# Pacing of the Pool engine's indirect gathers and scatters across the three message passes of the GNN kernel

A Trainium2 kernel in raw Bass, reviewed for correctness before it was run.

## The reference

~~~python
import numpy as np
import jax
import jax.numpy as jnp
def _softmax(x, axis=-1):
    return jax.nn.softmax(x, axis=axis)
def _gelu(x):
    return jax.nn.gelu(x, approximate=True)
def _silu(x):
    return jax.nn.silu(x)
def _sigmoid(x):
    return jax.nn.sigmoid(x)
def _layernorm(x, axis=-1, eps=1e-05):
    m = jnp.mean(x, axis=axis, keepdims=True)
    v = jnp.var(x, axis=axis, keepdims=True)
    return (x - m) / jnp.sqrt(v + eps)
def _scatter_add(tgt, idx, src, axis=0):
    return tgt.at[idx].add(src)
def _segment_sum(src, seg, n):
    return jax.ops.segment_sum(src, seg, n)
kernel_name = 'mk_gnn_resnorm_d2_gnn_r8_118ed0'
def setup_inputs(seed: int=0):
    np.random.seed(seed)
    _w = jnp.asarray
    def _rec_inputs():
        import jax
        import jax.numpy as jnp
        _gk = jax.random.key(seed)
        x = -0.0002117 + 1 * jax.random.normal(jax.random.fold_in(_gk, 1), (6250, 256), jnp.float32)
        _s = jax.random.randint(jax.random.fold_in(_gk, 2), (50000,), 0, 6250, jnp.int32)
        _d = jax.random.randint(jax.random.fold_in(_gk, 3), (50000,), 0, 6250, jnp.int32)
        _loop = jnp.arange(6250, dtype=jnp.int32)
        src = jnp.concatenate([_s, _d, _loop])
        dst = jnp.concatenate([_d, _s, _loop])
        _o = jnp.argsort(dst, stable=True)
        src = src[_o]
        dst = dst[_o]
        edge_weight = jax.random.uniform(jax.random.fold_in(_gk, 13), (106250,), jnp.float32, 0.0, 0.999998)
        edge_weight_n2 = jax.random.uniform(jax.random.fold_in(_gk, 14), (106250,), jnp.float32, 0.0, 0.999998)
        return (x, src, dst, edge_weight, edge_weight_n2)
    x, src, dst, edge_weight, edge_weight_n2 = _rec_inputs()
    def _L0_gnn_setup():
        import jax, jax.numpy as jnp
        import numpy as np
        N_NODES = 12500
        N_EDGES = 100000
        DIM = 256
        EPS = 1e-05
        key = jax.random.key(seed)
        ks = jax.random.split(key, 12)
        H = DIM
        s = 1.0 / np.sqrt(H)
        s2 = 1.0 / np.sqrt(2 * H)
        return {'feat': jax.random.normal(ks[0], (N_NODES, DIM), dtype=jnp.float32), 'src': jax.random.randint(ks[1], (N_EDGES,), 0, N_NODES, dtype=jnp.int32), 'dst': jax.random.randint(ks[2], (N_EDGES,), 0, N_NODES, dtype=jnp.int32), 'iw': jax.random.uniform(ks[3], (N_EDGES,), dtype=jnp.float32), 'ow': jax.random.uniform(ks[4], (N_EDGES,), dtype=jnp.float32), 'gamma': jnp.ones((DIM,), jnp.float32), 'beta': jnp.zeros((DIM,), jnp.float32), 'W_in': jax.random.uniform(ks[5], (H, H), jnp.float32, -s, s), 'b_in': jax.random.uniform(ks[6], (H,), jnp.float32, -s, s), 'W_out': jax.random.uniform(ks[7], (H, H), jnp.float32, -s, s), 'b_out': jax.random.uniform(ks[8], (H,), jnp.float32, -s, s), 'W_x2i': jax.random.uniform(ks[9], (2 * H, 2 * H), jnp.float32, -s2, s2), 'b_x2i': jax.random.uniform(ks[10], (2 * H,), jnp.float32, -s2, s2), 'W_h2h': jax.random.uniform(ks[11], (H, 2 * H), jnp.float32, -s, s)}
    _L0_gnn_all = _L0_gnn_setup()
    _L0_gnn_in = {k: v for k, v in _L0_gnn_all.items() if k in ('gamma', 'beta', 'W_in', 'b_in', 'W_out', 'b_out', 'W_x2i', 'b_x2i', 'W_h2h')}
    del _L0_gnn_all
    def _L1_gnn_setup():
        import jax, jax.numpy as jnp
        import numpy as np
        N = 12500
        E = 400000
        F_IN = 256
        F_OUT = 256
        def _spmm(edge_index, edge_weight, x, n):
            dst, src = (edge_index[0], edge_index[1])
            msg = edge_weight[:, None] * x[src]
            return jax.ops.segment_sum(msg, dst, num_segments=n)
        key = jax.random.key(seed)
        k1, k2, k3, k4, k5 = jax.random.split(key, 5)
        feature = jax.random.normal(k1, (N, F_IN), dtype=jnp.float32)
        edge_index = jax.random.randint(k2, (2, E), 0, N)
        edge_weight = jax.random.uniform(k3, (E,), dtype=jnp.float32)
        stdv = 1.0 / np.sqrt(F_OUT)
        weight = jax.random.uniform(k4, (F_IN, F_OUT), dtype=jnp.float32, minval=-stdv, maxval=stdv)
        bias = jax.random.uniform(k5, (F_OUT,), dtype=jnp.float32, minval=-stdv, maxval=stdv)
        return {'feature': feature, 'edge_weight': edge_weight, 'weight': weight, 'bias': bias, 'edge_index': edge_index, 'mode': 2}
    _L1_gnn_all = _L1_gnn_setup()
    _L1_gnn_in = {k: v for k, v in _L1_gnn_all.items() if k in ('weight', 'bias')}
    del _L1_gnn_all
    return {'x': x, 'src': src, 'dst': dst, 'edge_weight': edge_weight, 'edge_weight_n2': edge_weight_n2, 'L0_gnn_gamma': _L0_gnn_in['gamma'], 'L0_gnn_beta': _L0_gnn_in['beta'], 'L0_gnn_W_in': _L0_gnn_in['W_in'], 'L0_gnn_b_in': _L0_gnn_in['b_in'], 'L0_gnn_W_out': _L0_gnn_in['W_out'], 'L0_gnn_b_out': _L0_gnn_in['b_out'], 'L0_gnn_W_x2i': _L0_gnn_in['W_x2i'], 'L0_gnn_b_x2i': _L0_gnn_in['b_x2i'], 'L0_gnn_W_h2h': _L0_gnn_in['W_h2h'], 'L1_gnn_weight': _L1_gnn_in['weight'], 'L1_gnn_bias': _L1_gnn_in['bias']}
def reference(x, src, dst, edge_weight, edge_weight_n2, L0_gnn_gamma, L0_gnn_beta, L0_gnn_W_in, L0_gnn_b_in, L0_gnn_W_out, L0_gnn_b_out, L0_gnn_W_x2i, L0_gnn_b_x2i, L0_gnn_W_h2h, L1_gnn_weight, L1_gnn_bias):
    import jax
    import jax.numpy as jnp
    def _L0_gnn_ref(feat, src, dst, iw, ow, gamma, beta, W_in, b_in, W_out, b_out, W_x2i, b_x2i, W_h2h):
        import jax, jax.numpy as jnp
        import numpy as np
        N_NODES = 12500
        N_EDGES = 100000
        DIM = 256
        EPS = 1e-05
        N = feat.shape[0]
        num_steps = 1
        mean = jnp.mean(feat, axis=0)
        var = jnp.var(feat, axis=0)
        h = (feat - mean) * jax.lax.rsqrt(var + EPS) * gamma + beta
        for _ in range(num_steps):
            feat_in = h @ W_in + b_in
            feat_out = h @ W_out + b_out
            a_in = jax.ops.segment_sum(feat_in[src] * iw[:, None], dst, num_segments=N)
            a_out = jax.ops.segment_sum(feat_out[dst] * ow[:, None], src, num_segments=N)
            a = jnp.concatenate((a_in, a_out), axis=1)
            xi = a @ W_x2i + b_x2i
            hh = h @ W_h2h
            i_i, i_n = jnp.split(xi, 2, axis=1)
            h_i, h_n = jnp.split(hh, 2, axis=1)
            input_gate = jax.nn.sigmoid(i_i + h_i)
            new_gate = jnp.tanh(i_n + h_n)
            h = new_gate + input_gate * (h - new_gate)
        return h
    def _L1_gnn_ref(feature, edge_weight, weight, bias, edge_index, mode):
        import jax, jax.numpy as jnp
        import numpy as np
        N = 12500
        E = 400000
        F_IN = 256
        F_OUT = 256
        def _spmm(edge_index, edge_weight, x, n):
            dst, src = (edge_index[0], edge_index[1])
            msg = edge_weight[:, None] * x[src]
            return jax.ops.segment_sum(msg, dst, num_segments=n)
        if mode in (1, 2):
            feature = feature - jnp.mean(feature, axis=0, keepdims=True)
        if mode == 2:
            std = jnp.std(feature, axis=0, ddof=1) + 0.0001
            feature = feature / std
        support = _spmm(edge_index, edge_weight, feature, feature.shape[0])
        output = support @ weight
        return output + bias
    edge_index = jnp.stack([src, dst])
    x = _layernorm(x + _L0_gnn_ref(x, src, dst, edge_weight, edge_weight_n2, L0_gnn_gamma, L0_gnn_beta, L0_gnn_W_in, L0_gnn_b_in, L0_gnn_W_out, L0_gnn_b_out, L0_gnn_W_x2i, L0_gnn_b_x2i, L0_gnn_W_h2h), axis=-1)
    x = _layernorm(x + _L1_gnn_ref(x, edge_weight, L1_gnn_weight, L1_gnn_bias, edge_index, 2), axis=-1)
    return x
_drawn_inputs = setup_inputs
def setup_inputs(seed=0):
    import zlib
    import numpy as np
    out = dict(_drawn_inputs(seed))
    spreads = {'L0_gnn_gamma': (1.0, 0.2), 'L0_gnn_beta': (0.0, 0.1)}
    factors = {'L0_gnn_b_x2i': 8.0}
    for name, (base, spread) in spreads.items():
        noise = np.random.default_rng([zlib.crc32(name.encode()), seed]).standard_normal(out[name].shape)
        drawn = base * np.exp(spread * noise) if base else spread * noise
        out[name] = jnp.asarray(drawn.astype(out[name].dtype))
    for name, factor in factors.items():
        out[name] = (out[name] * factor).astype(out[name].dtype)
    return out
~~~

## The kernel before

This version passed the check below.

Parts that the change does not touch are left out, as marked.

~~~python
import concourse.bass as bass
import concourse.mybir as mybir
from contextlib import ExitStack
P = 128
N, D, E = 6250, 256, 106250
NT = -(-N // P)
NTP = NT + 1
FULL = N // P
TAIL = N - FULL * P
CPG = 4
GE = CPG * P
NG = -(-(E // GE + NT) // 8) * 8
NG_PLAIN = -(-(-(-E // GE)) // 8) * 8
NC = NG * CPG
NM = NG_PLAIN * CPG
NX = NC - NM
UR = 256
NU = E // UR + NT
RW = 4
SUMS = 258
MW = 260
MROWS = NG * GE
SPAN = 6
SPANS = FULL // SPAN
FIRST = 20
GATES = 3
RING = 4
LAST_ROWS = 8
LAST_HOTS = 6
LAST_SUMS = 4
PARTS = E // GE + NT
GATHERED = NG_PLAIN
FREED = GATHERED - LAST_ROWS
UNIT_BITS = 9
FIRST_END = E // GE
EPS = 1e-5
# ... lines 37 to 39 left out
ALU = mybir.AluOpType
ACT = mybir.ActivationFunctionType
AX = mybir.AxisListType
# ... lines 43 to 63 left out
def gnn_program(nc, x, src, dst, edge_weight, edge_weight_n2, gamma, beta, w_in, b_in, w_out, b_out,
                w_x2i, b_x2i, w_h2h, w_l1, b_l1, out):
    ctx = ExitStack()
    with ctx:
        def sb(name, shape, dt=F32):
            return ctx.enter_context(nc.sbuf_tensor(name, shape, dt))
        def dram(name, shape, dt=F32):
            return nc.dram_tensor(name, shape, dt, kind="Internal").ap()
        class Semaphores(dict):
            def __missing__(self, name):
                self[name] = ctx.enter_context(nc.semaphore(name))
                return self[name]
        S = Semaphores()
# ... lines 77 to 84 left out
        X_AT = RING * CPG * MW + 2 * NC
        COLUMNS_W = 4 * D + 7 * NC
# ... lines 87 to 111 left out
        slot_f, src_f, place = (columns[:, 4 * D + k * NC:4 * D + (k + 1) * NC] for k in range(3))
        slot, src_id = slot_f.bitcast(I32), src_f.bitcast(I32)
        raw_si, raw_di = area(0, [NC], I32), area(NC, [NC], I32)
        raw_place = slot_f
        raw = [area(2 * NC, [NC]), half_unit, area(X_AT - 2 * NC, [NC]), area(X_AT - NC, [NC])]
        carried = columns[:, 4 * D + 3 * NC:4 * D + 7 * NC].rearrange("p (c k) -> p c k", k=RW)
        BACK_W = 2 * CPG * PARTS
# ... lines 119 to 183 left out
        last_hot = [hot[:, k, :, :] for k in range(2)] + [area(hot_at + 2304 + k * GE, [CPG, P]) for k in range(LAST_HOTS - 2)]
        last_rows = arena[:, BACK_W:BACK_W + LAST_ROWS * CPG * D].rearrange("p (k c) -> p k c", k=LAST_ROWS)
        assert LAST_ROWS & LAST_ROWS - 1 == 0 and BACK_W <= 4 * D + NC and BACK_W + LAST_ROWS * CPG * D <= COLUMNS_W + 2048
        assert PARTS % (4 * RING) == 0 and PARTS <= NG
        slot_row = low_tab[0:1, 0:PARTS]
        parts_i, parts_n = (area(hot_at + 4928 + k * PARTS, [PARTS])[0:1, :] for k in range(2))
# ... lines 190 to 202 left out
        def bank(name, n=1):
            return ctx.enter_context(nc.psum_tensor(name, [P, n * 2 * D], F32))
# ... lines 205 to 215 left out
        PLAIN, ALL = NG_PLAIN // RING, NG // RING
        PAIRS = NU // 2
# ... lines 218 to 220 left out
        PACKED = NTP // 2
        LOW_BITS, WIN_BITS = 13, 6
        RANKED = 14
        CLEARED = 2 * NTP // 5
        BASES_T = 5
        LAST = PARTS
        LAST_TURNS = LAST // RING
        LOADS_W = 9 * 16
        STATS = FULL // 2 + 1
        SUMMED = FULL // (2 * RING)
        SQUARED = SUMMED + 1 + FULL // 4
        SHIFTS = SQUARED + 5
        XPAIRS = FULL // 2
        X_SHIFT = 1 + XPAIRS // RING
        PREP = RANKED
        BATCHES = -(-NT // RING)
        TURN_LAG, WEIGH_LAG, FINAL_LAG = 2, 3, 4
# ... lines 238 to 254 left out
        def _(sp):
# ... lines 256 to 279 left out
            sp.wait_ge(S["low_tabs"], 32)
            def x_load(q, s):
                sp.dma_start(xs[:, s, :].rearrange("p (t d) -> p t d", t=2),
                             x[2 * q * P:(2 * q + 2) * P, :].rearrange("(t p) d -> p t d", p=P)).then_inc(S[f"xs_loaded{s}"], 16)
            sp.dma_start(xt[0:TAIL, :], x[FULL * P:N, :]).then_inc(S["xt_loaded"], 16)
            for q in range(XPAIRS):
                need(sp, S["x_used"], q - RING + 1)
                x_load(q, q % RING)
            for q in range(XPAIRS):
                need(sp, S["x_used"], XPAIRS - RING + q + 1 if q < RING else 0)
                need(sp, S["x_sq_used"], q - RING + 1)
                x_load(q, q % RING)
            sp.wait_ge(S["const_made"], 1)
            sp.dma_start(const_rows.rearrange("(o k) n -> o (k n)", o=1), const_row.rearrange("p k n -> p (k n)")).then_inc(S["const_moved"], 16)
            sp.wait_ge(S["const_moved"], 16)
            def out_loads(g, s):
                need(sp, S["out_mm"], g - RING + 1)
                r = nc.sync.value_load(low_tab[0:1, bass.ds(g, 1)]).with_bounds(min_val=0, max_val=N - P)
                sp.dma_start(tab[:, s, :], x[bass.ds(r, P), :]).then_inc(S[f"out_load{s}"], 16)
            def out_turn(i, first=False):
                for s in range(RING):
                    out_loads(RING * i + s, s)
                    if first and s == 1:
                        sp.wait_ge(S["prep_mm"], 4)
                        sp.dma_start(cx, x[0:P, :]).then_inc(S["cx_loaded"], 16)
                        sp.wait_ge(S["slots_ready"], 1)
                        sp.dma_start(in_w_row.rearrange("p (k d) -> p k d", d=D),
                                     zeros[0:1, :, 0:D].broadcast_to([1, NTP * P // D, D])).then_inc(S["row_cleared"], 16)
                    if s == (3 if first else 2) and is_tile(i):
                        sp.wait_ge(S["c_h"], i + 1)
                        sp.wait_ge(S["c_turned"], i + 1)
                        if isinstance(i, int) and i + 1 == FULL:
                            sp.dma_start(cx[0:TAIL, :], x[FULL * P:N, :]).then_inc(S["cx_loaded"], 16)
                        elif is_tile(i + 1):
                            sp.dma_start(cx, x[bass.ds((i + 1) * P, P), :]).then_inc(S["cx_loaded"], 16)
                    if s == 3 and is_tile(i):
                        sp.wait_ge(S["c_sum"], i + 1)
                        sp.dma_start(gate_rows[bass.ds(i * P, P), :], cg).then_inc(S["c_stored"], 16)
            out_turn(0, first=True)
            for i in range(1, FULL - 1):
                out_turn(i)
            for i in range(FULL - 1, PLAIN):
                out_turn(i)
            with sp.If(general):
                with sp.Fori(PLAIN, ALL) as i:
                    for s in range(RING):
                        out_loads(RING * i + s, s)
            for k in range(RING):
                sp.wait_ge(S[f"sent{k}"], 16 * CPG * PLAIN)
            with sp.If(general):
                for k in range(RING):
                    sp.wait_ge(S[f"sent{k}"], 16 * CPG * ALL)
            def back_load(q, k):
                need(sp, S["back_mm"], 2 * (q - RING + 1))
                need(sp, S["back_kept"], 2 * (q - RING + 1))
                units = units_of(nc.sync, q)
                for u in range(2):
                    sp.dma_start(pair[:, k, 2 * u:2 * u + 2, :].rearrange("p j c -> p (j c)"),
                                 message_units[bass.ds(units[u], 1), :, :].rearrange("o p c -> p (o c)")).then_inc(S[f"back_load{k}"], 16)
            for k in range(RING):
                back_load(k, k)
            for i in range(1, PAIRS // RING):
                for k in range(RING):
                    back_load(RING * i + k, k)
            def gates_load(t, s):
                need(sp, S["gate_sums"], t - GATES + 1)
                need(sp, S["xn_made"], t - GATES + 1)
                sp.dma_start(gates_in[:, s, 0:3 * D], gate_rows[bass.ds(t * P, P), :]).then_inc(S[f"gates_load{s}"], 16)
                if isinstance(t, int) and t == FULL:
                    sp.dma_start(gates_in[0:TAIL, s, 3 * D:4 * D], x[FULL * P:N, :]).then_inc(S[f"gates_load{s}"], 16)
                else:
                    sp.dma_start(gates_in[:, s, 3 * D:4 * D], x[bass.ds(t * P, P), :]).then_inc(S[f"gates_load{s}"], 16)
            sp.wait_ge(S["w_turned"], 1)
            sp.dma_start(w1[:, :, :], w_l1.rearrange("(k p) n -> p k n", p=P)).then_inc(S["weights"], 16)
            sp.dma_start(b1_b[:, :], row_view(b_l1).broadcast_to([P, D])).then_inc(S["weights"], 16)
            sp.wait_ge(S["c_stored"], 16 * NT)
            sp.wait_ge(S["sums_done"], 1)
            sp.dma_start(const_b.rearrange("p k n -> p (k n)"),
                         const_rows.rearrange("(o k) n -> o (k n)", o=1).broadcast_to([P, 4 * D])).then_inc(S["const_moved"], 16)
            def x1_store(k, n=SPAN):
                sp.wait_ge(S["x1_made"], k * SPAN + n)
                sp.dma_start(x1_table[bass.ds(k * (SPAN * P), n * P), :].rearrange("(t p) d -> p t d", p=P),
                             node_c[:, bass.ds(k * SPAN, n), 0:D]).then_inc(S["x1_stored"], 16)
            for t in range(3 * SPAN):
                gates_load(t, t % GATES)
            with sp.Fori(3, SPANS) as i:
                for s in range(SPAN):
                    gates_load(SPAN * i + s, s % GATES)
                    if s == SPAN - 1:
                        x1_store(i - 3)
            gates_load(FULL, 0)
            for k in range(SPANS - 3, SPANS - 1):
                x1_store(k)
            x1_store(SPANS - 1, SPAN + 1)
            for g in range(GATHERED):
                sp.wait_ge(S[f"second_rows{g % LAST_ROWS}"], (g // LAST_ROWS + 1) * 16 * CPG)
                sp.sem_inc(S["second_landed"], 1)
                if 0 <= g - 3 < FREED:
                    done = nc.sync.value_load(free_row[0:1, g - 3:g - 2], min_val=1, max_val=LAST)
                    sp.wait_ge(S["second_mm"], done)
                    sp.sem_inc(S["second_freed"], 1)
            sp.wait_ge(S["result_stored0"], 16 * (BATCHES // 2 + 2))
            sp.wait_ge(S["result_stored1"], 16 * (BATCHES // 2))
        @block.gpsimd
        def _(pool):
            link = Chain(pool, S["constants"])
            nc.gpsimd.memset(ones[:, :], 1.0)
            link(nc.gpsimd.memset(ident[:, :], 0.0))
            link(nc.gpsimd.affine_select(out=ident[:, :], in_=ident[:, :], compare_op=ALU.not_equal, fill=1.0,
                                         base=0, pattern=[[-1, P]], channel_multiplier=1))
            link(nc.gpsimd.affine_select(out=upper[:, :], in_=ones[:, :], compare_op=ALU.is_gt, fill=0.0,
                                         base=0, pattern=[[1, P]], channel_multiplier=-1))
            nc.gpsimd.memset(zeros[:, :, :], 0.0)
            nc.gpsimd.memset(eps_c[:, :], EPS)
            nc.gpsimd.iota(iota[:, :], [[1, P]], base=0, channel_multiplier=0, allow_small_or_imprecise_dtypes=True)
            nc.gpsimd.iota(iota_u, [[UR, NU]], base=0, channel_multiplier=0, allow_small_or_imprecise_dtypes=True)
            nc.gpsimd.iota(pcol[:, :], [[0, 1]], base=0, channel_multiplier=1, allow_small_or_imprecise_dtypes=True)
            nc.gpsimd.iota(iota_w[:, :], [[1, NTP]], base=0, channel_multiplier=0,
                           allow_small_or_imprecise_dtypes=True).then_inc(S["constants"], 2)
            pool.wait_ge(S["flagged"], 1)
            general = nc.gpsimd.value_load(flag[0:1, 0:1], min_val=0, max_val=1)
            with pool.If(general):
                pool.wait_ge(S["re_cleared"], 16 * (NG // 16))
                with pool.Fori(0, NC // RING) as i:
                    pool.wait_ge(S["re_staged"], i + 1)
                    pool.sem_inc(S["may"], 1)
                    for j in range(RING):
                        nc.gpsimd.indirect_dma_start(
                            out=records, out_offset=bass.IndirectOffsetOnAxis(ap=stage[:, j, 0:1], axis=0),
                            in_=rec_put[:, j, :], in_offset=None, bounds_check=NG * GE - 1, oob_is_err=False).then_inc(S["re_put"], 16)
            def gather(s, ids):
                for j in range(CPG):
                    nc.gpsimd.indirect_dma_start(
                        out=big[:, s, j, 0:D], out_offset=None, in_=x,
                        in_offset=bass.IndirectOffsetOnAxis(ap=ids[:, j:j + 1], axis=0)).then_inc(S[f"in_rows{s}"], 16)
            def scatter(s, ids):
                for j in range(CPG):
                    nc.gpsimd.indirect_dma_start(
                        out=messages, out_offset=bass.IndirectOffsetOnAxis(ap=ids[:, j:j + 1], axis=0),
                        in_=big[:, s, j, :], in_offset=None).then_inc(S[f"sent{s}"], 16)
            def of_group(table, g):
                return table[:, g * CPG:(g + 1) * CPG]
            pool.wait_ge(S["sources_made"], 1)
            for g in range(RING * FIRST):
                if g >= RING:
                    pool.wait_ge(S["in_mm"], g - RING + 1)
                gather(g % RING, of_group(src_id, g))
            pool.wait_ge(S["slots_ready"], 1)
            for g in range(NG_PLAIN):
                pool.wait_ge(S["out_msg"], g + 1)
                pool.wait_ge(S["out_carried"], g + 1)
                scatter(g % RING, of_group(slot, g))
            with pool.If(general):
                with pool.Fori(PLAIN, ALL) as i:
                    for s in range(RING):
                        pool.wait_ge(S["out_msg"], RING * i + s + 1)
                        pool.wait_ge(S["out_carried"], RING * i + s + 1)
                        pool.sem_inc(S["may"], 1)
                        scatter(s, stage[:, s, :])
                for k in range(RING):
                    pool.wait_ge(S[f"sent{k}"], 16 * CPG * ALL)
            for g in range(RING * FIRST, NG_PLAIN):
                if g < RING * (FIRST + 1):
                    pool.wait_ge(S[f"sent{g % RING}"], 16 * CPG * PLAIN)
                else:
                    pool.wait_ge(S["in_mm"], g - RING + 1)
                gather(g % RING, of_group(src_id, g))
            with pool.If(general):
                with pool.Fori(PLAIN, ALL) as i:
                    for s in range(RING):
                        pool.wait_ge(S["in_staged"], RING * (i - PLAIN) + s + 1)
                        pool.sem_inc(S["may"], 1)
                        gather(s, stage[:, s, :])
            def x_and_new(t, s):
                pool.wait_ge(S["gates_made"], t + 1)
                need(pool, S["e_y"], t - 1)
                pool.sem_inc(S["may"], 1)
                new = gb[:, s % 2, D:2 * D]
                nc.gpsimd.tensor_tensor(hn[:, s % 2, :], gates_in[:, s % GATES, 2 * D:3 * D], new, ALU.subtract).then_inc(S["hn_made"], 1)
                nc.gpsimd.tensor_tensor(xn[:, s % 2, :], new, gates_in[:, s % GATES, 3 * D:4 * D], ALU.add).then_inc(S["xn_made"], 1)
                y = tile_of(node_c, t)
                pool.wait_ge(S["hn_made"], t + 1)
                nc.gpsimd.tensor_tensor(y, hn[:, s % 2, :], gb[:, s % 2, 0:D], ALU.mult).then_inc(S["e_m"], 1)
                pool.wait_ge(S["xn_made"], t + 1)
                pool.wait_ge(S["e_m"], t + 1)
                pool.sem_inc(S["may"], 1)
                nc.gpsimd.tensor_tensor(y, y, xn[:, s % 2, :], ALU.add).then_inc(S["e_y"], 1)
            over_tiles(pool, x_and_new, turn=SPAN)
            pool.wait_ge(S["x1_stored"], 16 * SPANS)
            pool.sem_inc(S["may"], 1)
            pool.wait_ge(S["back_kept"], 2 * PAIRS)
            pool.sem_inc(S["may"], 1)
            for g in range(GATHERED):
                k = g % LAST_ROWS
                if g >= LAST_ROWS:
                    pool.wait_ge(S["second_freed"], g - LAST_ROWS + 1)
                for j in range(CPG):
                    nc.gpsimd.indirect_dma_start(
                        out=last_rows[:, (g + 1) % LAST_ROWS, j * D:(j + 1) * D], out_offset=None, in_=x1_table,
                        in_offset=bass.IndirectOffsetOnAxis(ap=back_id[:, g * CPG + j:g * CPG + j + 1], axis=0)).then_inc(S[f"second_rows{k}"], 16)
        @block.scalar
        def _(act):
            full2 = (E - P * GE) // GE
            rest = E - (P + full2) * GE
            act.wait_ge(S["pads_set"], 1)
            even = full2 // 16 * 16
            for a, to, loaded in edges:
                v = to.rearrange("p (h q) -> p h q", h=2)
                act.dma_start(v[even:full2, 1, :],
                              a[(P + even) * GE:(P + full2) * GE].rearrange("(g q) -> g q", q=GE)).then_inc(S[loaded], 16)
                act.dma_start(v[full2:full2 + 1, 1, 0:rest],
                              a[(P + full2) * GE:E].rearrange("(g q) -> g q", g=1)).then_inc(S[loaded], 16)
            act.wait_ge(S["constants"], 5)
            nc.scalar.activation(node_a[:, CLEARED:NTP, :], zeros[:, :, 0:D].broadcast_to([P, NTP - CLEARED, D]),
                                 ACT.Copy).then_inc(S["sums_cleared"], 1)
            act.wait_ge(S["weight_loaded"], 16 * 8)
            for d, s in ((wio[:, :, 0:D], w_in.rearrange("(k p) n -> p k n", p=P)),
                         (wio[:, :, D:2 * D], w_out.rearrange("(k p) n -> p k n", p=P)),
                         (wx[:, :, :], w_x2i.rearrange("(k p) n -> p k n", p=P)),
                         (wh[:, :, :], w_h2h.rearrange("(k p) n -> p k n", p=P)),
                         (gamma_b[:, :], row_view(gamma).broadcast_to([P, D])),
                         (beta_b[:, :], row_view(beta).broadcast_to([P, D])),
                         (bio_b[:, 0:D], row_view(b_in).broadcast_to([P, D])),
                         (bio_b[:, D:2 * D], row_view(b_out).broadcast_to([P, D])),
                         (bx_b, row_view(b_x2i).broadcast_to([P, 2 * D]))):
                act.dma_start(d, s).then_inc(S["weights"], 16)
            act.wait_ge(S["flagged"], 1)
            general = nc.scalar.value_load(flag[0:1, 0:1], min_val=0, max_val=1)
            def x_square(q, s, p=P, n=2):
                act.wait_ge(S["x_shifted"], q + 1)
                act.sem_inc(S["may"], 1)
                nc.scalar.activation(xs[0:p, s, 0:n * D], xs[0:p, s, 0:n * D], ACT.Square).then_inc(S["x_sq"], 1)
            def in_scale(i, s):
                act.wait_ge(S[f"in_rows{s}"], (i + 1) * 16 * CPG)
                for j in range(CPG):
                    last = nc.scalar.activation(big[:, s, j, 0:D], big[:, s, j, 0:D], ACT.Copy,
                                                scale=carried[:, bass.ds((RING * i + s) * CPG + j, 1), 1])
                last.then_inc(S["in_scaled"], 1)
            def scale_turn(i):
                for s in range(RING):
                    in_scale(i, s)
            for n in range(4):
                act.wait_ge(S["weights_turned"], n + 1)
                to = carried[:, n % 2 * NC // 2:(n % 2 + 1) * NC // 2, 1 - n // 2]
                nc.scalar.activation(to.rearrange("p (g j) -> p g j", j=CPG), ps[4 + n % 2][:, :].rearrange("p (j g) -> p g j", j=CPG),
                                     ACT.Copy).then_inc(S["weights_copied"], 1)
            act.wait_ge(S["weights_copied"], 4)
            scale_turn(0)
            act.wait_ge(S["lows"], 1)
            nc.scalar.activation(ident_lines, ident[:, :], ACT.Copy)
            nc.scalar.activation(place_lines, raw_place, ACT.Copy).then_inc(S["weights_copied"], 1)
            for i in range(1, X_SHIFT):
                scale_turn(i)
            for i in range(X_SHIFT, X_SHIFT + XPAIRS // RING):
                for s in range(RING):
                    in_scale(i, s)
                    x_square(RING * (i - X_SHIFT) + s, s)
            x_square(XPAIRS, 0, TAIL, 1)
            scale_turn(X_SHIFT + XPAIRS // RING)
            act.wait_ge(S["x_var"], 1)
            nc.scalar.activation(scale_b[:, :], scale_b[:, :], ACT.Sqrt, bias=eps_c[:, :]).then_inc(S["x_var"], 1)
            for i in range(RANKED, PREP + 2):
                scale_turn(i)
            def weights_turned():
                act.wait_ge(S["prep_mm"], 1)
                nc.scalar.activation(w_t[:, 0:4, :], ps[3][:, :].rearrange("p (k n) -> p k n", k=4), ACT.Copy)
                nc.scalar.activation(w_t[:, 4:8, :], ps[0][:, :].rearrange("p (k n) -> p k n", k=4), ACT.Copy).then_inc(S["prep_out"], 1)
            def biases_turned():
                act.wait_ge(S["prep_mm"], 2)
                nc.scalar.activation(bio_t, ps[1][:, :].rearrange("p (k n) -> p k n", k=4), ACT.Copy).then_inc(S["prep_out"], 1)
            def constants():
                act.wait_ge(S["prep_mm"], 3)
                act.wait_ge(S["x_sq_used"], XPAIRS + 1)
                for k in range(2):
                    last = nc.scalar.activation(const_row[:, k, :], ps[2 * k][0:1, :], ACT.Copy)
                last.then_inc(S["const_made"], 1)
            for n, step in ((2, weights_turned), (3, biases_turned), (4, constants)):
                for s in range(RING):
                    in_scale(PREP + n, s)
                    if s == 1:
                        step()
            for i in range(PREP + 5, FIRST - 1):
                scale_turn(i)
            for s in range(RING - 1):
                in_scale(FIRST - 1, s)
            def out_messages(i, s):
                g = RING * i + s
                act.wait_ge(S["out_mm"], g + 1)
                need(act, S[f"sent{s}"], i * 16 * CPG)
                for j in range(CPG):
                    b = ps[2 * (s % 2) + j // 2]
                    last = nc.scalar.activation(big[:, s, j, 0:D], b[:, (j % 2) * D:(j % 2 + 1) * D], ACT.Copy,
                                                scale=carried[:, bass.ds(g * CPG + j, 1), 0])
                last.then_inc(S["out_msg"], 1)
            def out_turn(i, tiles, first=False):
                for s in range(RING):
                    if not (first and s < 2):
                        out_messages(i, s)
                    if s == 0 and tiles:
                        act.wait_ge(S["c_turned"], i + 1)
                        need(act, S["c_mm"], i)
                        nc.scalar.activation(ct, ps[4][:, D:2 * D], ACT.Copy).then_inc(S["c_out"], 1)
            out_messages(0, 0)
            in_scale(FIRST - 1, RING - 1)
            out_messages(0, 1)
            out_turn(0, True, first=True)
            for i in range(1, NT):
                out_turn(i, True)
            for i in range(NT, PLAIN):
                out_turn(i, False)
            with act.If(general):
                with act.Fori(PLAIN, ALL) as i:
                    out_turn(i, False)
            def keep(q, k):
                v = nc.scalar.value_load(two_dests[0:1, bass.ds(q, 1)]).with_bounds(min_val=0, max_val=(CPG // 2 * PARTS - 1) * (1 + (1 << UNIT_BITS)))
                to = [(v & ((1 << UNIT_BITS) - 1)).with_bounds(min_val=0, max_val=CPG // 2 * PARTS - 1),
                      (v >> UNIT_BITS).with_bounds(min_val=0, max_val=CPG // 2 * PARTS - 1)]
                units = units_of(nc.scalar, q)
                act.wait_ge(S["back_rel"], q + 1)
                for u in range(2):
                    need(act, S["back_kept"], 2 * q + u)
                    nc.scalar.activation(back_ids[:, bass.ds(units[u], 1), :].rearrange("p o j -> p (o j)"),
                                         pair[:, k, 2 * u:2 * u + 2, D + 3], ACT.Copy)
                    nc.scalar.activation(back_units[:, bass.ds(to[u], 1), :, :].rearrange("p o j k -> p (o j) k"),
                                         pair[:, k, 2 * u:2 * u + 2, D + 1:D + 3], ACT.Copy).then_inc(S["back_kept"], 1)
            back_units = back.rearrange("p (n j) k -> p n j k", j=2)
            back_ids = back_id.rearrange("p (n j) -> p n j", j=2)
            act.wait_ge(S["w_turned"], 1)
# ... lines 608 to 704 left out
        def _(pe):
# ... lines 706 to 758 left out
            def x_sum(i, s):
                pe.wait_ge(S[f"xs_loaded{s}"], 16 * i)
                nc.tensor.matmul(ps[0][:, :], ones[:, :], xs[:, s, :], start=isinstance(i, int) and i == 1 and s == 0, stop=False).then_inc(S["x_used"], 1)
            def x_square_sum(i, s):
                pe.wait_ge(S["x_sq"], RING * (i - X_SHIFT) + s - 1)
                nc.tensor.matmul(ps[1][:, :], ones[:, :], xs[:, (s - 2) % RING, :], start=isinstance(i, int) and i == X_SHIFT and s == 2,
                                 stop=False).then_inc(S["x_sq_used"], 1)
            def first_square_sums(i, s):
# ... lines 767 to 851 left out
            def out_turn(i, tiles, first=False):
                for s in range(RING):
                    g, h = RING * i + s, s % 2
                    if not (first and s < 2):
                        out_mm(g, h)
                    if s % 2:
                        pe.wait_ge(S["w_hot"], g + 1)
                        pe.wait_ge(S["out_carried"], g + 1)
                        need(pe, S["w_added"], g - 1)
                        if s == 1 and tiles:
                            pe.wait_ge(S["c_out"], i + 1)
                        for k in range(2):
# ... lines 864 to 866 left out
                            last.then_inc(S["w_mm"], 1)
                    if s == 0 and tiles:
                        pe.wait_ge(S["cx_loaded"], (i + 1) * 16)
                        need(pe, S["c_out"], i)
# ... lines 871 to 873 left out
                        last.then_inc(S["c_turned"], 1)
                    if s == 1 and tiles:
                        pe.wait_ge(S["c_out"], i + 1)
                        need(pe, S["c_sum"], i)
# ... lines 878 to 955 left out
            def second_turn(i, after=None):
                for s in range(RING):
# ... lines 958 to 960 left out
                    rows = nc.tensor.value_load(slot_row[0:1, g:g + 1], min_val=1, max_val=GATHERED)
                    k = (rows & (LAST_ROWS - 1)).with_bounds(min_val=0, max_val=LAST_ROWS - 1)
                    pe.wait_ge(S["second_landed"], rows)
                    need(pe, S["second_added"], g - LAST_SUMS + 1)
# ... lines 965 to 975 left out
            def pairs(i, s):
                if s % 2:
                    pair_sum(2 * (i - SUMMED - 1) + s // 2, s // 2, first=isinstance(i, int) and i == SUMMED + 1 and s == 1)
            second_turn(SUMMED + 1, pairs)
            for i in range(SUMMED + 2, SQUARED):
# ... lines 981 to 1025 left out
        def _(dve):
            link = Chain(dve, S["dve_chain"])
            V = nc.vector
# ... lines 1029 to 1148 left out
            def stage_in(g, s):
                V.tensor_copy(stage[:, s, :], src_id[:, bass.ds(g * CPG, CPG)]).then_inc(S["in_staged"], 1)
            dve.sem_inc(S["edges_final"], 1)
            def copy_columns(n, to):
# ... lines 1153 to 1158 left out
            dve.wait_ge(S["columns_copied"], 2)
            link(V.tensor_scalar(src_id, win_b, float(N - 1), None, ALU.min))
            dve.sem_inc(S["sources_made"], 1)
            low_high()
# ... lines 1163 to 1239 left out
            def in_turn(i, beside=(), first=False, last=False, between=None, numbers=numbers_in):
                for s in range(RING):
# ... lines 1242 to 1244 left out
                    for step in steps[:1]:
                        step()
                    if s == 0 and not first:
                        lows = two_lows(i - 1, 2)
                    elif s % 2:
                        lows = two_lows(i, s - 1)
                    if not (first and s == 0):
                        add_in(g - 1, (s - 1) % RING, lows[(s - 1) % 2])
                        if staged_turn(i) and not (last and s > 0):
                            stage_in(g + RING - 1, (s - 1) % RING)
                    for step in steps[1:]:
                        step()
                    if between and s == 2:
                        between()
            def staged_turn(i):
# ... lines 1260 to 1305 left out
            RANKS_X = 3 * (X_SHIFT - 1)
# ... lines 1307 to 1398 left out
            def main_slots(lo, hi):
                turn_slots(link, slot[:, lo:hi], rank[:, lo:hi], mask_i[:, lo:hi], scan_i[:, lo:hi])
            def first_slots():
                dve.wait_ge(S["weights_copied"], 5)
# ... lines 1403 to 1414 left out
            def out_hots(i, s, numbers=numbers_out, hots=None):
                g, h = RING * i + s, s % 2
                dve.wait_ge(S["places_spread"], g + 1)
                need(dve, S["out_mm"], 2 if isinstance(i, int) and g == 2 else g - 1)
                spread = ps[5] if hots is None else ps[6]
                V.tensor_scalar(hot_flat(h) if hots is None else hots, spread[:, :], pcol[:, :], None, ALU.is_equal).then_inc(S["out_hot"], 1)
                need(dve, S[f"sent{s}"], i * 16 * CPG)
                carry = V.tensor_copy(big[:, s, :, D:D + RW], carried[:, bass.ds(g * CPG, CPG), :])
                if staged_turn(i):
                    carry = V.tensor_copy(stage[:, s, :], slot[:, bass.ds(g * CPG, CPG)])
                carry.then_inc(S["out_carried"], 1)
                need(dve, S["w_mm"], g - 1)
# ... lines 1427 to 1429 left out
            def out_turn(i, tiles, first=False):
                for s in range(RING):
                    g, h = RING * i + s, s % 2
                    if not (isinstance(i, int) and i == 0 and s < 2):
                        out_hots(i, s)
                    if s == 2:
                        add_weights(i, 0)
                    elif s == 0 and not first:
                        add_weights(i - 1, 2)
                    if s == 0 and tiles:
                        chain = Chain(dve, S["c_chain"], i)
                        dve.wait_ge(S["cx_loaded"], (i + 1) * 16)
# ... lines 1442 to 1444 left out
                        V.tensor_tensor(row, row, mean_b[:, :], ALU.add).then_inc(S["c_h"], 1)
                    if s == 2 and tiles:
                        dve.wait_ge(S["c_mm"], i + 1)
                        V.tensor_tensor(cg[:, 0:2 * D], ps[7][:, :], bx_b, ALU.add).then_inc(S["c_sum"], 1)
# ... lines 1449 to 1482 left out
            with dve.If(general):
# ... lines 1484 to 1493 left out
                with dve.Fori(0, NTP) as w:
                    chain = Chain(dve, S["re_base"], 2 * NTP + 7 + 2 * w)
                    chain(V.tensor_scalar(m, win_x, iota_w[:, bass.ds(w, 1)], diag[:, bass.ds(w, 1)], ALU.is_equal, ALU.mult))
                    chain(V.tensor_tensor(rest_code, rest_code, m, ALU.add))
                turn_slots(Chain(dve, S["re_base"], 4 * NTP + 7), slot[:, NM:NC], rest_code, code, free)
                out_turn(PLAIN, False, first=True)
                with dve.Fori(PLAIN + 1, ALL) as i:
# ... lines 1501 to 1503 left out
                for k in range(RING):
                    dve.wait_ge(S[f"sent{k}"], 16 * CPG * ALL)
            dve.wait_ge(S["w_added"], NG_PLAIN)
            dve.sem_inc(S["w_summed"], 1)
# ... lines 1508 to 1528 left out
            def both(g):
                before, now, after = (pairs_of(n) for n in (g - 1, g, g + 1))
                ahead = g == RING * FIRST
                if len(now) > 1 and not ahead:
                    rel_pair(now[1])
                for n in range(2):
                    if n < len(before):
                        add_pair(before[n])
                    if n == 0 and len(now) > 1 and not ahead:
                        hot_pair(now[1])
                if g % 2 == 0:
# ... lines 1540 to 1826 left out
_INS = ["x", "src", "dst", "edge_weight", "edge_weight_n2", "L0_gnn_gamma", "L0_gnn_beta", "L0_gnn_W_in",
        "L0_gnn_b_in", "L0_gnn_W_out", "L0_gnn_b_out", "L0_gnn_W_x2i", "L0_gnn_b_x2i", "L0_gnn_W_h2h",
        "L1_gnn_weight", "L1_gnn_bias"]
def kernel(**inputs):
# ... lines 1831 to 1836 left out
    for name in _INS:
        a = _np.ascontiguousarray(inputs[name])
        arrays[f"in_{name}"] = a
        args.append(nc.dram_tensor(f"in_{name}", a.shape, _mybir.dt.from_np(a.dtype), kind="ExternalInput").ap())
    args.append(nc.dram_tensor("out_0", (N, D), _mybir.dt.float32, kind="ExternalOutput").ap())
# ... lines 1842 to 1845 left out
~~~

## The change

The change limits how many indirect DMAs the Pool queue keeps outstanding. Each group of four indirect DMAs issues its first one at once. It then holds the other three until every DMA of the previous group has landed. The wait reuses the completion semaphores that the row gathers, message scatters and second-layer gathers already raise, so no new semaphore or buffer is needed.

~~~diff
--- before.py
+++ after.py
@@ -406,15 +406,19 @@
                     for j in range(RING):
                         nc.gpsimd.indirect_dma_start(
                             out=records, out_offset=bass.IndirectOffsetOnAxis(ap=stage[:, j, 0:1], axis=0),
                             in_=rec_put[:, j, :], in_offset=None, bounds_check=NG * GE - 1, oob_is_err=False).then_inc(S["re_put"], 16)
-            def gather(s, ids):
+            def gather(s, ids, paced=None):
                 for j in range(CPG):
+                    if paced and j == 1:
+                        pool.wait_ge(S[f"in_rows{(s - 1) % RING}"], paced * 16 * CPG)
                     nc.gpsimd.indirect_dma_start(
                         out=big[:, s, j, 0:D], out_offset=None, in_=x,
                         in_offset=bass.IndirectOffsetOnAxis(ap=ids[:, j:j + 1], axis=0)).then_inc(S[f"in_rows{s}"], 16)
-            def scatter(s, ids):
+            def scatter(s, ids, paced=None):
                 for j in range(CPG):
+                    if paced and j == 1:
+                        pool.wait_ge(S[f"sent{(s - 1) % RING}"], paced * 16 * CPG)
                     nc.gpsimd.indirect_dma_start(
                         out=messages, out_offset=bass.IndirectOffsetOnAxis(ap=ids[:, j:j + 1], axis=0),
                         in_=big[:, s, j, :], in_offset=None).then_inc(S[f"sent{s}"], 16)
             def of_group(table, g):
@@ -422,14 +426,14 @@
             pool.wait_ge(S["sources_made"], 1)
             for g in range(RING * FIRST):
                 if g >= RING:
                     pool.wait_ge(S["in_mm"], g - RING + 1)
-                gather(g % RING, of_group(src_id, g))
+                gather(g % RING, of_group(src_id, g), (g - 1) // RING + 1)
             pool.wait_ge(S["slots_ready"], 1)
             for g in range(NG_PLAIN):
                 pool.wait_ge(S["out_msg"], g + 1)
                 pool.wait_ge(S["out_carried"], g + 1)
-                scatter(g % RING, of_group(slot, g))
+                scatter(g % RING, of_group(slot, g), (g - 1) // RING + 1)
             with pool.If(general):
                 with pool.Fori(PLAIN, ALL) as i:
                     for s in range(RING):
                         pool.wait_ge(S["out_msg"], RING * i + s + 1)
@@ -473,8 +477,10 @@
                 k = g % LAST_ROWS
                 if g >= LAST_ROWS:
                     pool.wait_ge(S["second_freed"], g - LAST_ROWS + 1)
                 for j in range(CPG):
+                    if g and j == 1:
+                        pool.wait_ge(S[f"second_rows{(g - 1) % LAST_ROWS}"], ((g - 1) // LAST_ROWS + 1) * 16 * CPG)
                     nc.gpsimd.indirect_dma_start(
                         out=last_rows[:, (g + 1) % LAST_ROWS, j * D:(j + 1) * D], out_offset=None, in_=x1_table,
                         in_offset=bass.IndirectOffsetOnAxis(ap=back_id[:, g * CPG + j:g * CPG + j + 1], axis=0)).then_inc(S[f"second_rows{k}"], 16)
         @block.scalar
~~~

## The check

The check is the build for the chip, then a run in the instruction-level simulator with its race detector on. The run must end, and the outputs must be finite and agree with the reference within bounds. The ways it can end:

A. it passes
B. a data race: two accesses to the same memory (SBUF, PSUM or DRAM) that nothing orders, a PSUM bank conflict among them
C. a semaphore race: a wait that different increments can meet, or an increment or clear that is not ordered with a wait and can change what the wait sees
D. deadlock or hang: instructions wait on each other for ever, whether the build finds the cycle, the simulator stops, or the run times out
E. NaN or inf turns up in an output or on the way
F. wrong values: finite, but they differ from the reference by more than the check allows
G. a read of memory that was never written or still holds another tile's data, or an access out of bounds
H. the build refuses the kernel: no space, an operand or instruction that the hardware rules do not allow, or a check of the builder such as low-precision accumulation
I. the chip stops the program with an error

## The review, before the run

The edit adds only waits, all on the Pool queue. No access pattern, increment, buffer or other engine's stream changes. What can break is a wrong threshold, a wait that cannot be met, or a threshold that mixed increments can reach.

**First gather, thresholds.** The argument is `(g - 1) // RING + 1` and the semaphore is `in_rows{(s - 1) % RING}`.
- g=0 gives (-1)//4+1 = 0, which is falsy, so there is no wait.
- g=1 waits for in_rows0 ≥ 64, which is group 0's four increments of 16.
- g=4 waits for in_rows3 ≥ 64 (group 3).
- g=5 waits for in_rows0 ≥ 128 (groups 0 and 4).
- g=79 waits for in_rows2 ≥ 79·16 − 0 = 64·(78//4+1) = 1280, after groups 2, 6, …, 78, which are 20 groups.

All counts are exact.

**Can different increments meet the wait?** Several DMAs in flight share one semaphore. The Trainium skill's DMA page warns that an intermediate value does not say which transfer landed. Here the threshold equals the total issued so far on that semaphore. The next DMAs on it belong to group g+3, which Pool issues later in program order. Every outstanding increment is therefore required. ACT's wait `(i + 1) * 16 * CPG` on the same semaphore is unchanged, and reuse of the slot is still held by `in_mm`.

**Scatter.** NG_PLAIN is 208 and the formula is the same on `sent{(s - 1) % RING}`.
- g=0 is skipped, g=1 needs 64 on sent0, and g=207 needs 64·52 = 3328 on sent2, which is its plain total.
- The later waits `16 * CPG * PLAIN` and `16 * CPG * ALL` still match, because no increment was added or removed.
- The `out_msg` and `out_carried` waits still come before j=0, so all four DMAs read a finished `big` slot.

**Second gather.** This loop deserves the least trust, because the slot is rotated (`(g + 1) % LAST_ROWS`) and SP waits on the same semaphores.
- The semaphore is indexed by `k = g % LAST_ROWS`, not by the rotated slot. The new wait uses `(g - 1) % LAST_ROWS`, so it follows the semaphore.
- g=1 needs 64 on second_rows0, g=8 needs 64 on second_rows7, and g=9 needs 128 on second_rows0.
- `if g and j == 1` skips g=0.
- Group g+7 is the next to raise that semaphore, and Pool issues it later.

**Deadlock.** Each new wait depends only on DMAs that Pool has already fully issued: all four of group g−1 precede j=0 of group g. Those transfers wait on nothing once issued.
- SP's release chain needs care. Pool's group g ≥ 8 waits for `second_freed` ≥ g−7. SP makes that increment at its iteration g−5, after groups up to g−5 have landed, and all of those were issued earlier.
- The `second_mm` wait inside that chain ran before the change. PE's `second_landed` requirement does not move, since delaying j=1..3 of group g holds back only group g and later ones.
- The last free needed is 207−7 = 200 = FREED.
- The 80 first gathers finish before any scatter, as before, and `in_mm` depends on earlier groups only.

**Data races.** An added wait only adds ordering edges. The j=0 DMA keeps its old guards, and j=1..3 follow it in the same queue with those guards still behind them.

**General path.** The dynamic loops call `gather(s, stage[:, s, :])` and `scatter(s, stage[:, s, :])`, so `paced` is None there. The remaining plain gathers, from group 80 on, also pass none.

**Build.** The names in_rows0–3, sent0–3 and second_rows0–7 already exist, so `Semaphores.__missing__` makes no new one. `(s - 1) % RING` is 3 at s=0. The values are Python integers, and the largest threshold (3328) is already used by SP. Pool already waits on its own DMAs' semaphores.

**Numerics and bounds.** Data, indices and arithmetic are untouched. The added latency is a few hundred short waits.

What remains is the omitted code: something there might raise these semaphores. The existing ACT and SP thresholds would already be wrong if it did.

Chances: A 94%, B 1%, C 1.5%, D 1.5%, E 0.2%, F 0.6%, G 0.4%, H 0.6%, I 0.2%.

Forecast: A

## The result

The version passed the check. It also gave the right result on a Trainium2 chip.

## An earlier try

An earlier version of this change failed with a semaphore race:

~~~text
SemaphoreRace: Pool (I-9254) waits for semaphore $169 in_rows0 >= 48, which can be met by Pool (I-9242) (incremented it to 16), Pool (I-9245) (incremented it to 32), Pool (I-9248) (incremented it to 48) and also by Pool (I-9245) (incremented it to 32), Pool (I-9248) (incremented it to 48), Pool (I-9251) (incremented it to 64): on hardware the wait may pass after either.
~~~

From that version to this one:

~~~diff
--- before.py
+++ after.py
@@ -401,42 +401,44 @@
             with pool.If(general):
                 pool.wait_ge(S["re_cleared"], 16 * (NG // 16))
                 with pool.Fori(0, NC // RING) as i:
                     pool.wait_ge(S["re_staged"], i + 1)
                     pool.sem_inc(S["may"], 1)
                     for j in range(RING):
                         nc.gpsimd.indirect_dma_start(
                             out=records, out_offset=bass.IndirectOffsetOnAxis(ap=stage[:, j, 0:1], axis=0),
                             in_=rec_put[:, j, :], in_offset=None, bounds_check=NG * GE - 1, oob_is_err=False).then_inc(S["re_put"], 16)
-            def gather(s, ids):
+            def gather(s, ids, paced=None):
                 for j in range(CPG):
+                    if paced and j == 1:
+                        pool.wait_ge(S[f"in_rows{(s - 1) % RING}"], paced * 16 * CPG)
                     nc.gpsimd.indirect_dma_start(
                         out=big[:, s, j, 0:D], out_offset=None, in_=x,
                         in_offset=bass.IndirectOffsetOnAxis(ap=ids[:, j:j + 1], axis=0)).then_inc(S[f"in_rows{s}"], 16)
-            def scatter(s, ids):
+            def scatter(s, ids, paced=None):
                 for j in range(CPG):
+                    if paced and j == 1:
+                        pool.wait_ge(S[f"sent{(s - 1) % RING}"], paced * 16 * CPG)
                     nc.gpsimd.indirect_dma_start(
                         out=messages, out_offset=bass.IndirectOffsetOnAxis(ap=ids[:, j:j + 1], axis=0),
                         in_=big[:, s, j, :], in_offset=None).then_inc(S[f"sent{s}"], 16)
             def of_group(table, g):
                 return table[:, g * CPG:(g + 1) * CPG]
             pool.wait_ge(S["sources_made"], 1)
             for g in range(RING * FIRST):
                 if g >= RING:
                     pool.wait_ge(S["in_mm"], g - RING + 1)
-                gather(g % RING, of_group(src_id, g))
-                pool.wait_ge(S[f"in_rows{g % RING}"], (g // RING * CPG + CPG - 1) * 16)
+                gather(g % RING, of_group(src_id, g), (g - 1) // RING + 1)
             pool.wait_ge(S["slots_ready"], 1)
             for g in range(NG_PLAIN):
                 pool.wait_ge(S["out_msg"], g + 1)
                 pool.wait_ge(S["out_carried"], g + 1)
-                scatter(g % RING, of_group(slot, g))
-                pool.wait_ge(S[f"sent{g % RING}"], (g // RING * CPG + CPG - 1) * 16)
+                scatter(g % RING, of_group(slot, g), (g - 1) // RING + 1)
             with pool.If(general):
                 with pool.Fori(PLAIN, ALL) as i:
                     for s in range(RING):
                         pool.wait_ge(S["out_msg"], RING * i + s + 1)
                         pool.wait_ge(S["out_carried"], RING * i + s + 1)
                         pool.sem_inc(S["may"], 1)
                         scatter(s, stage[:, s, :])
                 for k in range(RING):
                     pool.wait_ge(S[f"sent{k}"], 16 * CPG * ALL)
@@ -470,22 +472,23 @@
             pool.wait_ge(S["x1_stored"], 16 * SPANS)
             pool.sem_inc(S["may"], 1)
             pool.wait_ge(S["back_kept"], 2 * PAIRS)
             pool.sem_inc(S["may"], 1)
             for g in range(GATHERED):
                 k = g % LAST_ROWS
                 if g >= LAST_ROWS:
                     pool.wait_ge(S["second_freed"], g - LAST_ROWS + 1)
                 for j in range(CPG):
+                    if g and j == 1:
+                        pool.wait_ge(S[f"second_rows{(g - 1) % LAST_ROWS}"], ((g - 1) // LAST_ROWS + 1) * 16 * CPG)
                     nc.gpsimd.indirect_dma_start(
                         out=last_rows[:, (g + 1) % LAST_ROWS, j * D:(j + 1) * D], out_offset=None, in_=x1_table,
                         in_offset=bass.IndirectOffsetOnAxis(ap=back_id[:, g * CPG + j:g * CPG + j + 1], axis=0)).then_inc(S[f"second_rows{k}"], 16)
-                pool.wait_ge(S[f"second_rows{k}"], (g // LAST_ROWS * CPG + CPG - 1) * 16)
         @block.scalar
         def _(act):
             full2 = (E - P * GE) // GE
             rest = E - (P + full2) * GE
             act.wait_ge(S["pads_set"], 1)
             even = full2 // 16 * 16
             for a, to, loaded in edges:
                 v = to.rearrange("p (h q) -> p h q", h=2)
                 act.dma_start(v[even:full2, 1, :],
~~~

## Which parts matter

Each of these was run through the same check:

- the change without its part at lines 477 to 477 (from `nc.gpsimd.indirect_dma_start(`) of the kernel before: passed the check

## Why

**What the change adds.** It adds only waits to the Pool queue. The kernel before passed the check, so the question is whether any new wait can be met by different increments, or never met at all.

**First gather.** The wait is `pool.wait_ge(S[f"in_rows{(s - 1) % RING}"], paced * 16 * CPG)`, with `paced` equal to `(g - 1) // RING + 1`. Each group raises its semaphore by 4 × 16 = 64. At g=1 Pool needs 64 on in_rows0 and only group 0 has been issued there. At g=5 it needs 128, which is groups 0 and 4. At g=79 it needs 20 × 64 = 1280 on in_rows2, which is groups 2, 6, …, 78. Each threshold equals everything issued so far on that semaphore. The next DMA on it belongs to group g+3, later in Pool's program, so no smaller subset of increments can satisfy the wait.

**What the earlier try decides.** It waited after each group on that group's own semaphore for `(g // RING * CPG + CPG - 1) * 16`. A threshold of 48 on in_rows0 means g // 4 = 0 and g % 4 = 0, so the reported wait is the one after group 0. Four DMAs were in flight and three increments sufficed. The tool names the first three as one way to meet it and the last three as another. The same formula stood in the scatter, and its counterpart with `LAST_ROWS` in the second-layer gather. The passing version moves the wait to the previous group and to that group's full count.

**Scatter.** The formula is the same on `sent`. The last group, g=207, needs 52 × 64 = 3328 on sent2, the same value as SP's `16 * CPG * PLAIN`. No increment was added or removed, so the older waits keep their counts.

**Second-layer gather.** The slot written is `(g + 1) % LAST_ROWS`, but the semaphore is `second_rows{k}` with `k = g % LAST_ROWS`. The new wait follows the semaphore: `(g - 1) % LAST_ROWS` with `((g - 1) // LAST_ROWS + 1) * 16 * CPG`. Group g+7 is the next to raise it, and Pool issues that group later.

**No cycle.** All four DMAs of group g-1 stand before the wait in Pool's order. They need nothing further once issued. SP's `second_freed` chain for group g rests on groups up to g-5 in SP's own loop, and the new wait holds back nothing earlier than j=1 of group g.

**A small slip that would break it.** Suppose the wait named the current group's semaphore, `in_rows{s}`, with the same threshold. At g=1 the wait would stand before j=1 to 3 of its own group. Pool would need 64 on in_rows1 with only 16 issued, and the other 48 would sit behind it in the same queue. That is a hang. Naming the rotated slot of group g-1, which is `g % LAST_ROWS`, would do the same in the last loop at g=1. Neither was run.

**What is not settled.** The version without the wait in the second-layer gather also passed, and so did the kernel before. The check therefore does not require these waits for correctness. Nothing shown says whether the pacing changes the run time, or whether it was needed on a chip.

## On a chip

This version also gave the right result on a Trainium2 chip. That does not say whether the pacing was needed there. By the skill page "DMA: Bandwidth & Descriptors", DMAs in flight may finish in any order, and waiting for everything issued so far on a semaphore, with no later DMA on it in flight, covers that. The timing effect of the pacing on a chip is not shown.

## The review in hindsight

The forecast was right. The deciding step was "the threshold equals the total issued so far on that semaphore", together with the remark that group g+3 is the next to raise it. That is exactly the property the earlier try lacked, with 48 awaited out of 64 in flight. Following the semaphore rather than the rotated slot in the second-layer gather was the other sound step.

Two statements are flawed, though neither changes the result. The review wrote "79·16 − 0 = 64·(78//4+1) = 1280", but 79 × 16 is 1264, and only the second expression is right.

It also wrote "The 80 first gathers finish before any scatter". The printed code shows only that Pool issues them before any scatter. Its last wait in that loop covers group 78, and g=0 of the scatter has no paced wait. ACT calls `out_messages(0, 0)` before `in_scale(FIRST - 1, RING - 1)`, which is where it waits for group 79. The no-deadlock argument needs only that the gathers are issued, so it stands.

## What to carry to other kernels

When a queue is throttled with a DMA completion semaphore, compare each threshold with the total issued on that semaphore at the point of the wait. If the threshold is smaller, different completions can meet it unless the later DMAs were issued only after the earlier ones had landed; the checker reported the earlier try as a semaphore race for this. If it is larger and the missing DMAs stand behind the wait in the same queue, the queue hangs. Check that the wait asks for the full total issued on that semaphore and that the semaphore is not raised again until after the wait, or that the later DMAs on it were issued only after the ones counted had landed. Where slots are rotated, take the index from the semaphore in `then_inc`, not from the buffer slot.
